# A change to a kernel

A Trainium2 kernel in raw Bass. Each change is traced through the code before it is run; then its result is given, and at the end why.

## The inputs

The reference program's inputs, by name, type and shape:

~~~text
L0_attn_x: float32 [2, 2048, 256]
L0_attn_w_qkv: float32 [768, 256]
L0_attn_w_o: float32 [256, 256]
L0_attn_w_qi: float32 [256, 256]
L0_attn_w_ki: float32 [64, 256]
L0_attn_w_wi: float32 [4, 256]
L0_ffn_cn_w1: float32 [256, 256]
L0_ffn_cn_b1: float32 [256]
L0_ffn_cn_w2: float32 [256, 128]
L0_ffn_cn_b2: float32 [128]
L0_ffn_cn_w3: float32 [128, 64]
L0_ffn_cn_b3: float32 [64]
L0_ffn_cn_w4: float32 [64, 1]
L0_ffn_cn_b4: float32 [1]
L0_ffn_gc_w1: float32 [256, 128]
L0_ffn_gc_b1: float32 [128]
L0_ffn_gc_w2: float32 [128, 64]
L0_ffn_gc_b2: float32 [64]
L0_ffn_gc_w3: float32 [64, 1]
L0_ffn_gc_b3: float32 [1]
L0_ffn_adaptive_range: float32 [1]
~~~

## The kernel

This version passes the check below. Parts that the changes do not touch are left out, as marked.

~~~python
import concourse.bass as bass
import numpy as np
from concourse import mybir
from contextlib import ExitStack
FP32 = mybir.dt.float32
BF16 = mybir.dt.bfloat16
FP8 = mybir.dt.float8e4
ALU = mybir.AluOpType
ACT = mybir.ActivationFunctionType
AX = mybir.AxisListType
B, S, D = 2, 2048, 256
H, DK = 16, 16
# ... lines 13 to 15 left out
P = 128
NT = S // P
GT = 4
GW = GT * P
NG = NT // GT
KD = D // P
QUAD = 4
NQ = H // QUAD
PW = 1024
RING = 3
PARTS = 3
Q_SLOTS = (0, 0, 0, 1, 1, 2)
K_SLOTS = (0, 1, 2, 0, 1, 0)
KR = len(Q_SLOTS) * DK
KM = KR + PARTS
VW = DK + 1
# ... lines 32 to 47 left out
def rope_tables():
    inv = (np.float32(1.0) / np.float32(10000.0) ** (np.arange(0, DK, 2, dtype=np.float32) / np.float32(DK))).astype(np.float32)
    ang = (np.arange(S, dtype=np.float32)[:, None] * inv).astype(np.float32)
# ... lines 51 to 125 left out
def prepare(nc, b, x, w, tabs, consts, keep, scratch):
    K99, V, kiT, wi = keep
    qkD, qiD = scratch
    identf, identb = consts
    with ExitStack() as ctx:
        sb = lambda n, s, d: ctx.enter_context(nc.sbuf_tensor(n, s, d))
# ... lines 132 to 136 left out
        xn = sb("xn", [P, NT, D], FP32)
        stats = sb("stats", [P, NT, 6], FP32)
        mv = sb("mv", [P, NT, 2], FP32)
        sd = sb("sd", [P, NT], FP32)
        rstd = sb("rstd", [P, NT], FP32)
        eps = sb("eps", [P, 1], FP32)
        xnT = sb("xnT", [P, KD, S], FP32)
        wqkv = sb("wqkv", [P, KD, 3 * D + HI], FP32)
# ... lines 145 to 149 left out
        t1 = sb("t1", [P, 2, 2 * D], FP32)
        t2 = sb("t2", [P, 2, 2 * D], FP32)
        rot = sb("rot", [P, 3, 2 * D], FP32)
        rem = sb("rem", [P, 3, 2 * D], FP32)
# ... lines 154 to 160 left out
        x_in = [sem(f"x_in{g}") for g in range(NG)]
        w_in, wi_in, tab_in = sem("w_in"), sem("wi_in"), sem("tab_in")
        eps_set, stats_done, mv_done, sd_done, rstd_done = (sem(n) for n in ("eps_set", "stats_done", "mv_done", "sd_done", "rstd_done"))
# ... lines 164 to 171 left out
        with nc.Block() as block:
            @block.sync
            def _(sp):
                xb = x.rearrange("(b t p) d -> b p t d", b=B, p=P)
                for g in range(NG):
                    sp.dma_start(xn[:, g * GT:(g + 1) * GT, :], xb[bass.ds(b, 1), :, g * GT:(g + 1) * GT, :].rearrange("o p t d -> (o p) t d")).then_inc(x_in[g], 16)
                sp.dma_start(wqkv[:, :, 0:3 * D], w["qkvT"].rearrange("(k p) n -> p k n", p=P)).then_inc(w_in, 16)
                sp.dma_start(wqkv[:, :, 3 * D:], w["wiT"].rearrange("(k p) n -> p k n", p=P)).then_inc(w_in, 16)
# ... lines 180 to 189 left out
                for g in range(NG):
# ... lines 191 to 196 left out
                load_keys(NG - 1)
                for g in range(NG):
                    sp.wait_ge(index_taken, 3 * (g + 1))
                    sp.dma_start(qiD[:, :, g * GW:(g + 1) * GW], qi[:, g % 2]).then_inc(qi_out[g % 2], 16)
                sp.wait_ge(k_in, 16 * len(K_SLOTS) * NG)
                for k in range(2):
                    sp.wait_ge(qi_out[k], 16 * (NG // 2))
            @block.vector
            def _(dve):
                dve.memset(eps[:], EPS).then_inc(eps_set, 1)
                for i in range(NT):
                    if i % GT == 0:
                        dve.wait_ge(x_in[i // GT], 16)
                    dve.bn_stats(out=stats[:, i, :], in_=xn[:, i, :]).then_inc(stats_done, 1)
                for i in range(NT):
                    dve.wait_ge(stats_done, i + 1)
                    dve.bn_aggr(out=mv[:, i, :], in_=stats[:, i, :]).then_inc(mv_done, 1)
                dve.wait_ge(sd_done, 1)
                dve.reciprocal(rstd[:], sd[:]).then_inc(rstd_done, 1)
                dve.wait_ge(rstd_done, 1)
                for i in range(NT):
                    dve.tensor_scalar(xn[:, i, :], xn[:, i, :], mv[:, i, 0:1], rstd[:, i:i + 1], ALU.subtract, ALU.mult).then_inc(xn_done, 1)
                dve.wait_ge(tab_in, 16 * len(tabs))
                def rope(i):
# ... lines 221 to 227 left out
                    dve.tensor_tensor(a, q, bc(cos, DK), ALU.mult).then_inc(t_done, 1)
                    dve.tensor_tensor(c[:, :, 0::2], q[:, :, 1::2], bc(nsin, DK // 2), ALU.mult).then_inc(t_done, 1)
                    dve.tensor_tensor(c[:, :, 1::2], q[:, :, 0::2], bc(sin, DK // 2), ALU.mult).then_inc(t_done, 1)
# ... lines 231 to 243 left out
            def _(pool):
                for i in range(NT + 2):
                    if i < NT:
# ... lines 247 to 250 left out
                        pool.tensor_tensor(rot[:, i % 3, :], t1[:, i % 2, :], t2[:, i % 2, :], ALU.add).then_inc(rot_done, 1)
                    if 1 <= i <= NT:
# ... lines 253 to 258 left out
                        pool.tensor_tensor(wide(rem, k), wide(rot, k), parts(k)[:, :, 0, :], ALU.subtract).then_inc(rem_done, 1)
                    if i >= 2:
# ... lines 261 to 263 left out
                        pool.tensor_tensor(parts(k)[:, :, 2, :], wide(rem, k), parts(k)[:, :, 1, :], ALU.subtract).then_inc(lo_done, 1)
            @block.scalar
            def _(act):
                act.wait_ge(mv_done, NT)
                act.wait_ge(eps_set, 1)
                act.activation(sd[:], mv[:, :, 1], ACT.Sqrt, bias=eps[:, 0:1]).then_inc(sd_done, 1)
                for i in range(NT + 2):
                    if i < NT:
                        act.wait_ge(turned, i + 1)
                        act.activation(xnT[:, :, i * P:(i + 1) * P], pT[i % 2][:], ACT.Copy).then_inc(xT_done, 1)
                    if 1 <= i <= NT:
                        k = i - 1
                        act.wait_ge(qkv_done, k + 1)
                        act.activation(V[:, k, 0:H * VW].rearrange("p (h d) -> p h d", d=VW)[:, :, 0:DK],
                                       pB[k % 2][:, 0:D].rearrange("p (h d) -> p h d", d=DK), ACT.Copy).then_inc(v_taken, 1)
                        act.activation(wi[:, k, :], pB[k % 2][:, D:D + HI], ACT.Copy).then_inc(v_taken, 1)
# ... lines 280 to 282 left out
                        act.activation(parts(k)[:, :, 0, :], wide(rot, k), ACT.Copy).then_inc(hi_done, 1)
                    if i >= 2:
                        k = i - 2
                        act.wait_ge(rem_done, k + 1)
                        act.activation(parts(k)[:, :, 1, :], wide(rem, k), ACT.Copy).then_inc(mid_done, 1)
                banks = pA + pB
                for n in range(3 * NG):
# ... lines 290 to 294 left out
                    act.activation(dst, banks[n % 4][:], ACT.Copy).then_inc(index_taken, 1)
            @block.tensor
            def _(pe):
                def turn(i):
# ... lines 299 to 301 left out
                    for k in range(KD):
                        mm = pe.transpose(pT[i % 2][:, k, :], xn[:, i, k * P:(k + 1) * P], identf[:])
                    mm.then_inc(turned, 1)
                def project(i):
# ... lines 306 to 309 left out
                    for dst, c0, c1 in ((pA, 0, 2 * D), (pB, 2 * D, 3 * D + HI)):
                        for k in range(KD):
                            mm = pe.matmul(dst[i % 2][:, 0:c1 - c0], xnT[:, k, i * P:(i + 1) * P], wqkv[:, k, c0:c1],
                                           start=(k == 0), stop=(k == KD - 1))
                    mm.then_inc(qkv_done, 1)
                def turn_parts(i):
                    pe.wait_ge(lo_done, i + 1)
                    for c in range(2):
                        if i >= 1:
                            pe.wait_ge(staged, 2 * (i - 1) + c + 1)
                        for hp in range(H // 2):
                            c0 = (c * (H // 2) + hp) * 2 * PARTS * DK
                            mm = pe.transpose(pS[c][0:2 * PARTS * DK, hp, :], split[:, i % 3, c0:c0 + 2 * PARTS * DK], identb[:])
                        mm.then_inc(split_turned, 1)
# ... lines 324 to 336 left out
                for n in range(3 * NG):
# ... lines 338 to 340 left out
                    for k in range(KD):
                        lhs = wki[:, k, :] if m == 2 else wqi[:, k, m * P:(m + 1) * P]
                        mm = pe.matmul(banks[n % 4][:], lhs, xnT[:, k, g * GW:(g + 1) * GW], start=(k == 0), stop=(k == KD - 1))
                    mm.then_inc(index_done, 1)
# ... lines 345 to 350 left out
def attention(nc, b, x, consts, keep, scratch):
    K99, V, kiT, wi = keep
    qkD, qiD, x2D = scratch
    identf, identb, hide, woT, tables = consts
# ... lines 355 to 357 left out
    with ExitStack() as ctx:
        sb = lambda n, s, d: ctx.enter_context(nc.sbuf_tensor(n, s, d))
# ... lines 360 to 366 left out
        sc = sb("sc", [P, 2, S], FP32)
        above = sb("above", [P, S], FP8)
        unread = sb("unread", [P, S], FP8)
# ... lines 370 to 395 left out
        work = sb("work", [P, S], FP32)
        bias = work[:, 0:S // 2].bitcast(BF16)
        junk = work[:, S // 2:].bitcast(BF16).rearrange("p (k w) -> p k w", k=2)
# ... lines 399 to 407 left out
        otok = sb("otok", [P, GT, D], FP32)
        otokT = relu[:, 0:2, :]
        xg = sb("xg", [P, GT, D], FP32)
# ... lines 411 to 444 left out
        with nc.Block() as block:
            @block.sync
            def _(sp):
                xb = x.rearrange("(b t p) d -> b p t d", b=B, p=P)
                x2 = x2D.rearrange("(b t p) d -> b p t d", b=B, p=P)
# ... lines 450 to 456 left out
                def store(u):
                    g, _ = st.attend(u)
                    sp.wait_ge(taken["out"], st.slot[("out", u)][1])
                    sp.dma_start(x2[bass.ds(b, 1), :, g * GT:(g + 1) * GT, :].rearrange("o p t d -> (o p) t d"), xg[:]).then_inc(x2_out, 16)
# ... lines 461 to 468 left out
                for u in range(st.n):
# ... lines 470 to 483 left out
                    if a and a[1] == NQ - 1:
                        n = st.groups.index(a[0]) + 2
                        if n < NG:
# ... lines 487 to 489 left out
                sp.wait_ge(x2_out, 16 * NG)
            @block.vector
            def _(dve):
# ... lines 493 to 497 left out
                def choose(u):
                    i, n = st.tile(u), st.width(u)
                    if i == 0:
                        dve.wait_ge(filled["mask"], u)
                        dve.memset(bias[:, 0:n], 0.0).then_inc(bias_done, 1)
# ... lines 503 to 507 left out
                    link(dve.tensor_scalar(rank[:], f[:, u % 2:u % 2 + 1], -0.5, (2 * TOPK - n) / 2, ALU.mult, ALU.add))
                    link(dve.tensor_scalar(is_rank[:], ranks, rank[:, 0:1], None, ALU.is_equal))
                    link(dve.scalar_tensor_tensor(rest, above[:, 0:n], BELOW, scores, ALU.mult, ALU.min))
# ... lines 511 to 513 left out
                    for a in range(2):
                        link(dve.tensor_tensor(picked[:, a, :], is_rank[:], best[:, a:a + RANKS], ALU.mult))
                    link(dve.tensor_reduce(last2[:], picked[:], AX.X, ALU.add))
                    dve.tensor_tensor(bad[:], last2[:, 1:2], last2[:, 0:1], ALU.is_ge).then_inc(bad_done, 1)
                    link(dve.tensor_scalar(bias[:, 0:n], scores, last2[:, 0:1], HIDE, ALU.is_lt, ALU.mult))
# ... lines 519 to 523 left out
                    with dve.If(rows > 0):
# ... lines 525 to 530 left out
                        dve.tensor_scalar(bias[:, 0:n], scores, TAKEN, HIDE, ALU.not_equal, ALU.mult).then_inc(long_way, 1)
# ... lines 532 to 534 left out
                def weigh(u, k, hp):
# ... lines 536 to 538 left out
                    for a, done in ((0, weighted), (1, taken["dot"])):
# ... lines 540 to 543 left out
                        dve.tensor_scalar(relu[:, n % 4, 0:w] if h else sc[:, u % 2, k0:k0 + w], ring[slot][:, a, 0:w], 0.0,
                                          wi[:, st.tile(u), h:h + 1], ALU.max, ALU.mult).then_inc(done, 1)
                def maximum(u, h, k):
# ... lines 547 to 552 left out
                    dve.tensor_tensor_reduce(out=junk[:, c % 2, 0:w], in0=view(key, w), in1=bias[:, k * PW:k * PW + w], scale=1.0, scalar=-3.0e38,
                                             op0=ALU.add, op1=ALU.max, accum_out=mx[:, k, h:h + 1]).then_inc(taken["max"], 1)
                def split_maxima(u):
# ... lines 556 to 560 left out
                    link(dve.tensor_scalar(mrem[:], last, -1.0, None, ALU.mult))
                    if u >= 1:
                        dve.wait_ge(m_turned, u)
                    for r in range(PARTS - 1):
                        link(dve.tensor_copy(msplit[:, r, :], mrem[:]))
                        link(dve.tensor_tensor(mrem[:], mrem[:], msplit[:, r, :], ALU.subtract))
                    dve.tensor_copy(msplit[:, PARTS - 1, :], mrem[:]).then_inc(msplit_done, 1)
                def norm(u):
# ... lines 569 to 571 left out
                    link(dve.reciprocal(rsum[:], o[:, :, :, DK]))
# ... lines 573 to 575 left out
                    for t in range(GT):
                        dve.tensor_tensor(dst[:, t], o[:, t, :, 0:DK], rsum[:, t].unsqueeze(2).to_broadcast([P, QUAD, DK]),
                                          ALU.mult).then_inc(normed, 1)
                def residual(u):
# ... lines 580 to 583 left out
                    dve.tensor_tensor(flat, view(("out", u)), flat, ALU.add).then_inc(taken["out"], 1)
# ... lines 585 to 616 left out
            def _(pool):
# ... lines 618 to 623 left out
                def set_range(u):
# ... lines 625 to 627 left out
                    link(pool.tensor_tensor(q1[:, 0:1], ab[:, 0:1], ab[:, 1:2], ALU.subtract))
                    link(pool.tensor_scalar(curve[:, 1:2], q1[:, 0:1], (n + 1 / 3) * STEP, None, ALU.mult))
                    link(pool.tensor_tensor(q1[:, 1:2], ab[:, 0:1], ab[:, 1:2], ALU.add))
                    link(pool.tensor_scalar(q1[:, 2:3], sides[:, 2:3], -SPREAD / (n - P), None, ALU.mult))
                    link(pool.tensor_scalar(curve[:, 0:1], q1[:, 1:2], -1.0, q1[:, 2:3], ALU.add, ALU.mult))
                    pool.tensor_scalar(v[:, 0:1], ab[:, 0:1], 0.5, None, ALU.subtract).then_inc(ranged, 1)
                def sum_heads(u, k, hp):
# ... lines 635 to 640 left out
                    for h in (2 * hp, 2 * hp + 1):
                        if h:
# ... lines 643 to 645 left out
                            pool.tensor_tensor(part, part, relu[:, a % 4, 0:w], ALU.add).then_inc(summed, 1)
                    if hp == HI // 2 - 1:
# ... lines 648 to 650 left out
                        link(pool.tensor_tensor(blocks, blocks, key_step.unsqueeze(1).to_broadcast([P, m, P]), ALU.add))
                        link(pool.tensor_tensor(blocks, blocks, block_step[:, k0 // P:k0 // P + m].unsqueeze(2).to_broadcast([P, m, P]), ALU.add))
# ... lines 653 to 667 left out
            def _(act):
# ... lines 669 to 678 left out
                def quad_out(u):
# ... lines 680 to 682 left out
                    act.activation(oT[:], pO[:], ACT.Copy).then_inc(oT_done, 1)
                def mask_out(u):
# ... lines 685 to 689 left out
                    act.activation(m[:, 0:i + 1, (u % GT) * P:(u % GT + 1) * P], v[:, 0:i + 1, :], ACT.Copy,
                                   scale=1.0 / HIDE, saturate=False).then_inc(taken["mask"], 1)
                def m_out(u):
# ... lines 693 to 695 left out
                    act.activation(mT[:, (u % GT) * P:(u % GT + 1) * P], pX[0:PARTS * H, :].bitcast(BF16)[:, 0:P], ACT.Copy).then_inc(mT_done, 1)
                def final(u):
# ... lines 698 to 701 left out
                    for k in range(KD):
                        act.wait_ge(ot_turned, KD * n + k + 1)
                        act.activation(otokT[:, k, :], pX[:], ACT.Copy).then_inc(otT_done, 1)
# ... lines 705 to 709 left out
                def trial(u, k):
                    if k == 0:
                        act.wait_ge(ranged, nth(u))
                    else:
                        link(act.activation(side[:], f[:, u % 2:u % 2 + 1], ACT.Sign, bias=minus_most[:, st.tile(u):st.tile(u) + 1]))
                        link(act.activation(v[:], side[:], ACT.Identity, bias=v[:, 0:1], scale=0.5 ** (k + 1)))
                    if k == TRIALS:
                        link(act.activation(v[:], v[:], ACT.Identity, bias=last_half[:, 0:1]))
                    link(act.activation(at[:], v[:], ACT.Identity, bias=curve[:, 1:2], scale=curve[:, 0:1]))
                    link(act.activation(minus_t[:], at[:], ACT.Identity, scale=v[:, 0:1]))
                def count(u, k):
# ... lines 721 to 735 left out
                    elif k == 1:
                        ins = act.activation(off, scores, ACT.Sign, bias=zero_bias[:, 0:1], accum_out=sides[:, 1:2], saturate=False)
                    elif k == 2:
                        ins = act.activation(off, scores, ACT.Abs, accum_out=sides[:, 2:3], saturate=False)
                    else:
                        ins = act.activation(above[:, 0:n] if k == COUNTS - 1 else off, scores, ACT.Sign, bias=minus_t[:, 0:1],
# ... lines 742 to 762 left out
            def _(pe):
# ... lines 764 to 772 left out
                def dots(u, k, hp):
# ... lines 774 to 777 left out
                    for a in range(2):
                        rows = slice(a * DI, (a + 1) * DI)
                        mm = pe.matmul(r[:, a, 0:w], qi[rows, u % 2, hp, :], kiT[rows, k0:k0 + w], start=True, stop=True)
                    mm.then_inc(filled["dot"], 1)
                def scores(u, j):
                    g, hq = st.attend(u)
                    c0 = max(0, j - GT * g) * P
                    for p in range(2):
                        r = slot(("exp", u, j, p))
                        for a in range(2):
                            h = hq * QUAD + 2 * p + a
                            pe.matmul(r[:, a, c0:GW], K99[:, h, j * P:(j + 1) * P], Q99[st.side(g)][:, h, c0:GW], start=True, stop=False)
                            mm = pe.matmul(r[:, a, c0:GW], hide[:], maskT[st.side(g)][:, j, c0:GW], start=False, stop=True)
                        mm.then_inc(filled["exp"], 1)
                def values(u, j):
# ... lines 793 to 798 left out
                    for q in range(QUAD):
                        h = hq * QUAD + q
                        mm = pe.matmul(pO[32 * q:32 * q + 32, c0:GW], V[:, j, h * VW:h * VW + 32], prob[:, (2 * n + q // 2) % 4, q % 2, c0:GW],
                                       start=(j == 0), stop=(j == GT * (g + 1) - 1))
                    mm.then_inc(pv_done, 1)
# ... lines 804 to 811 left out
                def turn_o(u):
# ... lines 813 to 819 left out
                    for t in range(GT):
                        mm = pe.transpose(pX[:, t * P:(t + 1) * P], oT[:, t * P:(t + 1) * P], identf[:])
                    mm.then_inc(o_turned, 1)
                def turn_mask(u):
# ... lines 824 to 826 left out
                    v = view(("mask", u)).bitcast(BF16)
                    for j in range(i + 1):
                        mm = pe.transpose(v[:, j * P:(j + 1) * P], bias[:, j * P:(j + 1) * P], identb[:])
                    mm.then_inc(filled["mask"], 1)
                def check(u):
                    pe.wait_ge(bad_done, nth(u))
                    slot(("check", u))
                    pe.matmul(view(("check", u))[0:1, 0:1], bad[:], one[:], start=True, stop=True).then_inc(filled["check"], 1)
                def max_scores(u, h, k):
                    g, t = st.groups[u // GT], u % GT
                    w = dict(st.parts(u))[k]
                    if t == 0 and h == 0 and k == 0:
                        pe.wait_ge(q_in[st.side(g)], 16 * len(Q_SLOTS) * (st.groups.index(g) // 2 + 1))
                    r = slot(("max", u, h, k))
                    for c in range(0, w, 512):
                        cw = min(512, w - c)
                        mm = pe.matmul(r[:, c // 512, 0:cw], Q99[st.side(g)][0:KR, h, t * P:(t + 1) * P], K99[0:KR, h, k * PW + c:k * PW + c + cw], start=True, stop=True)
                    mm.then_inc(filled["max"], 1)
                def turn_m(u):
                    pe.wait_ge(msplit_done, u + 1)
                    if u > GT:
                        pe.wait_ge(normed, GT * (u - GT))
                    elif u >= 1:
                        pe.wait_ge(mT_done, u)
                    if ("project",) in st.plan[u]:
                        pe.wait_ge(otT_done, KD * (st.groups.index(st.attend(u - 1)[0]) + 1))
                    pe.transpose(pX[0:PARTS * H, :].bitcast(BF16)[:, 0:P], msplit[:, :, :].rearrange("p r h -> p (r h)"), identb[:]).then_inc(m_turned, 1)
                def project(u):
                    n = st.groups.index(st.attend(u)[0])
                    pe.wait_ge(normed, GT * (u - GT + 1))
                    for k in range(KD):
                        if k:
                            pe.wait_ge(otT_done, KD * n + k)
                        for t in range(GT):
                            mm = pe.transpose(pX[:, t * P:(t + 1) * P], otok[:, t, k * P:(k + 1) * P], identf[:])
                        mm.then_inc(ot_turned, 1)
                    pe.wait_ge(otT_done, KD * (n + 1))
                    slot(("out", u))
                    v = view(("out", u))
                    for t in range(GT):
                        for k in range(KD):
                            mm = pe.matmul(v[:, t * D:(t + 1) * D], otokT[:, k, t * P:(t + 1) * P], woT[:, k, :], start=(k == 0), stop=(k == KD - 1))
                    mm.then_inc(filled["out"], 1)
                for e in st.dots(0) + st.dots(1):
                    dots(*e)
                for u in range(st.n):
                    for e in st.plan[u]:
                        if e[0] == "a":
                            chunk(u, e[1])
                        elif e[0] == "m":
                            max_scores(u, *e[1:])
                        elif e[0] == "d":
                            dots(u + 2, *e[1:])
                        elif e[0] == "project":
                            project(u - 1)
                        elif e[0] == "end":
                            values(u, GT * (st.attend(u)[0] + 1) - 1)
                        elif e[0] == "mask":
                            turn_mask(u)
                        elif e[0] == "turn_m":
                            turn_m(u)
                        elif e[0] == "check":
                            check(u)
                        elif e[0] == "turn_o":
                            turn_o(u)
                project(st.n - 1)
        clear(nc, sems)
# ... lines 894 to 899 stand in the diff
        sems = []
        def sem(n):
# ... lines 902 to 908 stand in the diff
        rstd = sb("frstd", [P, NTA], FP32)
        eps = sb("feps", [P, 1], FP32)
        hT = sb("hT", [P, KD, B * S], FP32)
        h1 = sb("h1", [P, 2, KD, GW], FP32)
        h2 = sb("h2", [P, 2, GW], FP32)
        h3 = sb("h3", [D4, 2, GW], FP32)
        th = sb("th", [P, 2, GW], FP32)
        tw = sb("tw", [P, 2, 2, GW], FP32)
        w1 = sb("w1", [P, KD, D], FP32)
        w2 = sb("w2", [P, KD, D2], FP32)
        w3 = sb("w3", [P, D4], FP32)
        w4 = sb("w4", [D4, P], FP32)
        g1 = sb("g1", [P, KD, D2], FP32)
        g2 = sb("g2", [P, D4], FP32)
        g3 = sb("g3", [D4, P], FP32)
        g3c = sb("g3c", [D4, 1], FP32)
        w4c = sb("w4c", [D4, 1], FP32)
        b1 = sb("b1", [P, KD], FP32)
        b2 = sb("b2", [P, 1], FP32)
        b3 = sb("b3", [D4, 1], FP32)
        b4 = sb("b4", [P, 1], FP32)
        c1 = sb("c1", [P, 1], FP32)
        c2 = sb("c2", [D4, 1], FP32)
        c3 = sb("c3", [P, 1], FP32)
        ar = sb("ar", [P, 1], FP32)
        half = sb("half", [P, 2], FP32)
        mean = sb("mean", [P, B, KD], FP32)
        gh1 = sb("gh1", [P, B], FP32)
        gh2 = sb("gh2", [D4, B], FP32)
        gt = sb("gt", [P, B], FP32)
        base = sb("base", [P, B], FP32)
        slope = sb("slope", [P, 1], FP32)
        pW = [ps(f"pW{k}", [P, 512], FP32) for k in range(8)]
        spare = (pW[3], pW[5], pW[7])
        x2_in = [sem(f"x2_in{g}") for g in range(NGA)]
        w_in, eps_set, stats_done, mv_done, sd_done, rstd_done = (sem(n) for n in ("fw_in", "feps_set", "fstats_done", "fmv_done", "fsd_done", "frstd_done"))
        hn_done, h_turned, hT_done, half_done, mean_done = (sem(n) for n in ("hn_done", "h_turned", "hT_done", "half_done", "mean_done"))
        gz1, gz2, gz3, ga1, ga2, ga3, coef = (sem(n) for n in ("gz1", "gz2", "gz3", "ga1", "ga2", "ga3", "coef"))
        z1, z2, z3, z4, a1, a2, a3, a4 = (sem(n) for n in ("z1", "z2", "z3", "z4", "a1", "a2", "a3", "a4"))
        c_done, tw_done, h_new, y_turned, y_done, y_out = (sem(n) for n in ("c_done", "tw_done", "h_new", "y_turned", "y_done", "y_out"))
        NC = CYCLES * NGA
        turned_at = {0: range(NG + NG // 2), 1: range(NG + NG // 2, NGA)}
        with nc.Block() as block:
            @block.sync
            def _(sp):
                x2v = x2D.rearrange("(t p) d -> p t d", p=P)
                for g in range(NGA):
                    sp.dma_start(x2[:, g * GT:(g + 1) * GT, :], x2v[:, g * GT:(g + 1) * GT, :]).then_inc(x2_in[g], 16)
                col = lambda a: a.rearrange("(p o) -> p o", o=1)
                kp = lambda a: a.rearrange("(k p) n -> p k n", p=P)
                loads = [(g1[:], kp(w["g1"])), (g2[:], w["g2"]), (g3c[:], w["g3"]), (c1[:], col(w["c1"])),
                         (c2[:], col(w["c2"])), (c3[:], w["c3"].partition_broadcast(P)), (ar[:], w["ar"].partition_broadcast(P)),
                         (b4[:], w["b4"].partition_broadcast(P)), (w1[:], kp(w["w1"])), (w2[:], kp(w["w2"])), (w3[:], w["w3"]),
                         (w4c[:], w["w4"]), (b1[:, 0:1], col(w["b1"][0:P])), (b1[:, 1:2], col(w["b1"][P:D])), (b2[:], col(w["b2"])), (b3[:], col(w["b3"]))]
                for dst, src in loads:
                    sp.dma_start(dst, src).then_inc(w_in, 16)
                ob = out.rearrange("(t p) d -> p t d", p=P)
                for g in range(NGA):
                    sp.wait_ge(y_done, GT * (g + 1))
                    sp.dma_start(ob[:, g * GT:(g + 1) * GT, :], x2[:, g * GT:(g + 1) * GT, :]).then_inc(y_out, 16)
                sp.wait_ge(y_out, 16 * NGA)
            NW = 16
            @block.vector
            def _(dve):
                dve.memset(eps[:], EPS).then_inc(eps_set, 1)
                for i in range(NTA):
                    if i % GT == 0:
                        dve.wait_ge(x2_in[i // GT], 16)
                    dve.bn_stats(out=stats[:, i, :], in_=x2[:, i, :]).then_inc(stats_done, 1)
                for i in range(NTA):
                    dve.wait_ge(stats_done, i + 1)
                    dve.bn_aggr(out=mv[:, i, :], in_=stats[:, i, :]).then_inc(mv_done, 1)
                dve.wait_ge(w_in, 16 * NW)
                dve.tensor_scalar(half[:, 0:1], b4[:], 0.5, None, ALU.mult).then_inc(half_done, 1)
                dve.tensor_scalar(half[:, 1:2], c3[:], 0.5, None, ALU.mult).then_inc(half_done, 1)
                dve.tensor_copy(w4[:], w4c[:, 0:1].to_broadcast([D4, P])).then_inc(half_done, 1)
                dve.tensor_copy(g3[:], g3c[:, 0:1].to_broadcast([D4, P])).then_inc(half_done, 1)
                dve.tensor_scalar(slope[:], ar[:], sign[:, 0:1], 0.3, ALU.mult, ALU.mult).then_inc(half_done, 1)
                dve.wait_ge(sd_done, 1)
                dve.reciprocal(rstd[:], sd[:]).then_inc(rstd_done, 1)
# ... lines 989 to 997 stand in the diff
                def coupling(b):
                    dve.wait_ge(ga3, b + 1)
                    dve.tensor_scalar(gt[:, b:b + 1], gt[:, b:b + 1], ar[:, 0:1], 0.7, ALU.mult, ALU.mult).then_inc(coef, 1)
                    dve.wait_ge(coef, 2 * b + 1)
                    dve.tensor_scalar(base[:, b:b + 1], gt[:, b:b + 1], 0.1, sign[:, 0:1], ALU.add, ALU.mult).then_inc(coef, 1)
                    dve.wait_ge(coef, 2 * b + 2)
                def outputs(g):
                    for i in range(g * GT, (g + 1) * GT):
                        dve.wait_ge(y_turned, i + 1)
                        dve.tensor_tensor(x2[:, i, :], spare[i % 3][:, 0:D], x2[:, i, :], ALU.add).then_inc(y_done, 1)
                for n in range(NC):
                    g = n % NGA
                    k = n % 2
                    cols = slice(g * GW, (g + 1) * GW)
                    if n < NGA and n % NG == 0:
                        coupling(n // NG)
                    dve.wait_ge(a4, n + 1)
                    dve.tensor_scalar(th[:, k, :], th[:, k, :], slope[:, 0:1], base[:, g // NG:g // NG + 1], ALU.mult, ALU.add).then_inc(c_done, 1)
                    dve.wait_ge(c_done, n + 1)
                    if n >= NGA:
                        dve.wait_ge(h_new, 2 * (n - NGA + 1))
                    if n >= 2:
                        dve.wait_ge(h_new, 2 * (n - 1))
                    dve.tensor_tensor(tw[:, k, 0, :], th[:, k, :], hT[:, 1, cols], ALU.mult).then_inc(tw_done, 1)
                    dve.tensor_tensor(tw[:, k, 1, :], th[:, k, :], hT[:, 0, cols], ALU.mult).then_inc(tw_done, 1)
# ... lines 1023 to 1030 stand in the diff
                act.wait_ge(mv_done, NTA)
                act.wait_ge(eps_set, 1)
                act.activation(sd[:], mv[:, :, 1], ACT.Sqrt, bias=eps[:, 0:1]).then_inc(sd_done, 1)
# ... lines 1034 to 1040 stand in the diff
                    act.wait_ge(gz2, b + 1)
                    act.activation(gh2[:, b:b + 1], pW[7][0:D4, 1:2], ACT.Gelu, bias=c2[:, 0:1]).then_inc(ga2, 1)
                    act.wait_ge(gz3, b + 1)
                    act.activation(gt[:, b:b + 1], pW[7][:, 2:3], ACT.Tanh, bias=half[:, 1:2], scale=0.5).then_inc(ga3, 1)
                for m in range(NC + 3):
                    for g in turned_at.get(m, ()):
                        take_turned(g)
                    if m == 0:
                        act.wait_ge(w_in, 16 * NW)
                        act.wait_ge(half_done, 5)
                    if m < NC:
                        n, k = m, m % 2
                        for q in range(KD):
                            act.wait_ge(z1, 2 * n + q + 1)
                            if n >= 2:
                                act.wait_ge(z2, n - 1)
                            act.activation(h1[:, k, q, :], pW[q][:], ACT.Gelu, bias=b1[:, q:q + 1]).then_inc(a1, 1)
                    if m in (1, NG):
                        global_net(m // NG)
                    if 1 <= m <= NC:
                        n = m - 1
                        k = n % 2
                        act.wait_ge(z2, n + 1)
                        if n >= 2:
                            act.wait_ge(z3, n - 1)
                        act.activation(h2[:, k, :], pW[2][:], ACT.Gelu, bias=b2[:, 0:1]).then_inc(a2, 1)
                    if 2 <= m <= NC + 1:
                        n = m - 2
                        k = n % 2
                        act.wait_ge(z3, n + 1)
                        if n >= 2:
                            act.wait_ge(z4, n - 1)
                        act.activation(h3[:, k, :], pW[4][0:D4, :], ACT.Gelu, bias=b3[:, 0:1]).then_inc(a3, 1)
                    if m >= 3:
                        n = m - 3
                        k = n % 2
                        act.wait_ge(z4, n + 1)
                        if n >= 2:
                            act.wait_ge(tw_done, 2 * (n - 1))
                        act.activation(th[:, k, :], pW[6][:], ACT.Tanh, bias=half[:, 0:1], scale=0.5).then_inc(a4, 1)
            @block.tensor
            def _(pe):
# ... lines 1083 to 1092 stand in the diff
                    for i in range(g * GT, (g + 1) * GT):
                        if i >= 3:
                            pe.wait_ge(y_done, i - 2)
                        for k in range(KD):
                            mm = pe.transpose(spare[i % 3][:, k * P:(k + 1) * P], hT[:, k, i * P:(i + 1) * P], identf[:])
                        mm.then_inc(y_turned, 1)
                def global_net(b):
                    pe.wait_ge(mean_done, b + 1)
                    for k in range(KD):
                        mm = pe.matmul(pW[7][:, 0:1], g1[:, k, :], mean[:, b, k:k + 1], start=(k == 0), stop=(k == KD - 1))
                    mm.then_inc(gz1, 1)
                    pe.wait_ge(ga1, b + 1)
# ... lines 1105 to 1111 stand in the diff
                        pe.wait_ge(w_in, 16 * NW)
                        pe.wait_ge(half_done, 5)
                    if m < NC:
                        n = m
                        cols = slice((n % NGA) * GW, (n % NGA + 1) * GW)
                        if n >= NGA:
                            pe.wait_ge(h_new, 2 * (n - NGA + 1))
                        else:
                            pe.wait_ge(hT_done, GT * (n + 1))
                        for q in range(KD):
                            if n >= 1:
                                pe.wait_ge(a1, 2 * (n - 1) + q + 1)
                            for k in range(KD):
                                mm = pe.matmul(pW[q][:], w1[:, k, q * P:(q + 1) * P], hT[:, k, cols], start=(k == 0), stop=(k == KD - 1))
                            mm.then_inc(z1, 1)
                    if m in (1, NG):
                        global_net(m // NG)
                    if 1 <= m <= NC:
                        n = m - 1
                        pe.wait_ge(a1, 2 * (n + 1))
                        if n >= 1:
                            pe.wait_ge(a2, n)
                        for k in range(KD):
                            mm = pe.matmul(pW[2][:], w2[:, k, :], h1[:, n % 2, k, :], start=(k == 0), stop=(k == KD - 1))
                        mm.then_inc(z2, 1)
                    if 2 <= m <= NC + 1:
                        n = m - 2
                        pe.wait_ge(a2, n + 1)
                        if n >= 1:
                            pe.wait_ge(a3, n)
                        pe.matmul(pW[4][0:D4, :], w3[:], h2[:, n % 2, :], start=True, stop=True).then_inc(z3, 1)
                    if 3 <= m <= NC + 2:
                        n = m - 3
                        pe.wait_ge(a3, n + 1)
# ... lines 1146 to 1153 stand in the diff
        sb = lambda n, s, d: ctx.enter_context(nc.sbuf_tensor(n, s, d))
        identf = sb("identf", [P, P], FP32)
        sign = sb("sign", [P, 1], FP32)
        x2D = nc.dram_tensor("x2_scratch", (B * S, D), FP32, kind="Internal").ap()
        attend_all(nc, x, w, tabs, ranks, x2D, identf, sign)
        feed_forward(nc, w, identf, sign, x2D, out)
def attend_all(nc, x, w, tabs, ranks, x2D, identf, sign):
    with ExitStack() as ctx:
        sb = lambda n, s, d: ctx.enter_context(nc.sbuf_tensor(n, s, d))
        K99 = sb("K99", [KM, H, S], BF16)
        V = sb("V", [P, NT, VP], FP32)
        kiT = sb("kiT", [P, S], FP32)
        wi = sb("wi", [P, NT, HI], FP32)
        identb = sb("identb", [P, P], BF16)
        hide = sb("hide", [P, P], BF16)
        woT = sb("woT", [P, KD, D], FP32)
        tables = sb("tables", [P, P + NT + RANKS + NT], FP32)
        qkD = [nc.dram_tensor(f"qk{c}_parts", (H * PARTS * DK, S), BF16, kind="Internal").ap() for c in range(2)]
        qiD = nc.dram_tensor("qi_scratch", (P, 2, S), FP32, kind="Internal").ap()
        zeroed = ctx.enter_context(nc.semaphore("zeroed"))
        const_done = ctx.enter_context(nc.semaphore("const_done"))
        ones_set = ctx.enter_context(nc.semaphore("ones_set"))
        wo_in = ctx.enter_context(nc.semaphore("wo_in"))
        with nc.sbuf_tensor("ones", [PARTS, S], BF16) as ones, nc.Block() as block:
            @block.sync
            def _(sp):
                sp.dma_start(woT[:], w["oT"].rearrange("(k p) n -> p k n", p=P)).then_inc(wo_in, 16)
                sp.dma_start(tables[:], ranks).then_inc(wo_in, 16)
                sp.wait_ge(ones_set, 2)
                for h in range(H):
                    sp.dma_start(K99[KR:KM, h, :], ones[:]).then_inc(wo_in, 16)
                sp.wait_ge(wo_in, 16 * (2 + H))
            @block.gpsimd
            def _(pool):
                pool.memset(identf[:], 0.0).then_inc(zeroed, 1)
                pool.memset(identb[:], 0.0).then_inc(zeroed, 1)
                pool.memset(sign[:], 1.0).then_inc(zeroed, 1)
                pool.memset(hide[:], 0.0).then_inc(zeroed, 1)
                pool.wait_ge(zeroed, 4)
                for m, one in ((identf, 1.0), (identb, 1.0), (hide, HIDE)):
                    pool.affine_select(out=m[:], in_=m[:], compare_op=ALU.not_equal, fill=one, base=0,
                                       pattern=[[-1, P]], channel_multiplier=1).then_inc(const_done, 1)
                pool.affine_select(out=sign[:], in_=sign[:], compare_op=ALU.is_gt, fill=-1.0, base=D // 4,
                                   pattern=[[0, 1]], channel_multiplier=-1).then_inc(const_done, 1)
                pool.wait_ge(const_done, 4)
            @block.vector
            def _(dve):
                dve.memset(V[:], 1.0).then_inc(ones_set, 1)
                dve.memset(ones[:], 1.0).then_inc(ones_set, 1)
                dve.wait_ge(ones_set, 2)
        clear(nc, [zeroed, const_done, ones_set, wo_in])
        keep = (K99, V, kiT, wi)
        with nc.Fori(0, B) as b:
            prepare(nc, b, x, w, tabs, (identf, identb), keep, (qkD, qiD))
            attention(nc, b, x, (identf, identb, hide, woT, tables), keep, (qkD, qiD, x2D))
_TURNED = {'L0_attn_w_qkv': 'qkvT', 'L0_attn_w_o': 'oT', 'L0_attn_w_qi': 'qiT', 'L0_attn_w_ki': 'kiT', 'L0_attn_w_wi': 'wiT'}
_PLAIN = {'L0_ffn_cn_w1': 'w1', 'L0_ffn_cn_b1': 'b1', 'L0_ffn_cn_w2': 'w2', 'L0_ffn_cn_b2': 'b2', 'L0_ffn_cn_w3': 'w3',
          'L0_ffn_cn_b3': 'b3', 'L0_ffn_cn_w4': 'w4', 'L0_ffn_cn_b4': 'b4', 'L0_ffn_gc_w1': 'g1', 'L0_ffn_gc_b1': 'c1',
          'L0_ffn_gc_w2': 'g2', 'L0_ffn_gc_b2': 'c2', 'L0_ffn_gc_w3': 'g3', 'L0_ffn_gc_b3': 'c3', 'L0_ffn_adaptive_range': 'ar'}
def kernel(**inputs):
    import numpy as _np
    import concourse.bacc as _bacc
    from concourse import mybir as _mybir
    from concourse.bass_utils import run_bass_kernel_spmd as _run
    nc = _bacc.Bacc("TRN2", target_bir_lowering=False, num_devices=1)
    arrays = {}
    def tensor(name, a):
# ... lines 1221 to 1224 left out
    x = tensor("x_dram", xs.reshape(B * S, D))
# ... lines 1226 to 1228 left out
    out = nc.dram_tensor("out_dram", (B * S, D), _mybir.dt.float32, kind="ExternalOutput").ap()
# ... lines 1230 to 1233 left out
~~~

## The check

Each version is built for the chip and then run in the instruction-level simulator with its race detector on. The run must end, and the outputs must be finite and agree with the reference within bounds. A version can fail by a data race, a semaphore race, a deadlock, NaN or inf, wrong values, a read of memory that it has not written, or a refusal by the build. The simulator fills memory that was never written with NaN and refuses most reads of bytes that still belong to an earlier tile.

## Change 1, to the kernel above

~~~diff
--- before.py
+++ after.py
@@ -894,6 +894,7 @@
 def feed_forward(nc, w, identf, sign, x2D, out):
     NTA, NGA = B * NT, B * NG
     D2, D4 = D // 2, D // 4
+    HN = 6
     with ExitStack() as ctx:
         sb = lambda n, s, d: ctx.enter_context(nc.sbuf_tensor(n, s, d))
         ps = lambda n, s, d: ctx.enter_context(nc.psum_tensor(n, s, d))
@@ -902,7 +903,7 @@
             sems.append(ctx.enter_context(nc.semaphore(n)))
             return sems[-1]
         x2 = sb("x2", [P, NTA, D], FP32)
-        hn = sb("hn", [P, 2, D], FP32)
+        hn = sb("hn", [P, HN, D], FP32)
         stats = sb("fstats", [P, NTA, 6], FP32)
         mv = sb("fmv", [P, NTA, 2], FP32)
         sd = sb("fsd", [P, NTA], FP32)
@@ -989,9 +990,9 @@
                 dve.wait_ge(rstd_done, 1)
                 for b in range(B):
                     for i in range(b * NT, (b + 1) * NT):
-                        if i >= 2:
-                            dve.wait_ge(h_turned, i - 1)
-                        dve.tensor_scalar(hn[:, i % 2, :], x2[:, i, :], mv[:, i, 0:1], rstd[:, i:i + 1], ALU.subtract, ALU.mult).then_inc(hn_done, 1)
+                        if i >= HN:
+                            dve.wait_ge(h_turned, i - HN + 1)
+                        dve.tensor_scalar(hn[:, i % HN, :], x2[:, i, :], mv[:, i, 0:1], rstd[:, i:i + 1], ALU.subtract, ALU.mult).then_inc(hn_done, 1)
                     dve.wait_ge(hT_done, (b + 1) * NT)
                     dve.tensor_reduce(mean[:, b, :], hT[:, :, b * S:(b + 1) * S], AX.X, ALU.add).then_inc(mean_done, 1)
                 dve.wait_ge(half_done, 5)
@@ -1023,8 +1024,9 @@
                     dve.wait_ge(tw_done, 2 * (n + 1))
                     dve.tensor_tensor(hT[:, 0, cols], hT[:, 0, cols], tw[:, k, 0, :], ALU.add).then_inc(h_new, 1)
                     dve.tensor_tensor(hT[:, 1, cols], hT[:, 1, cols], tw[:, k, 1, :], ALU.subtract).then_inc(h_new, 1)
-                    if n > NC - NGA:
-                        outputs(g - 1)
+                    if n > NC - NGA + 1:
+                        outputs(g - 2)
+                outputs(NGA - 2)
                 outputs(NGA - 1)
             @block.scalar
             def _(act):
@@ -1034,7 +1036,7 @@
                 def take_turned(g):
                     for i in range(g * GT, (g + 1) * GT):
                         act.wait_ge(h_turned, i + 1)
-                        act.activation(hT[:, :, i * P:(i + 1) * P], spare[i % 2][:, 0:D].rearrange("p (k q) -> p k q", q=P), ACT.Copy).then_inc(hT_done, 1)
+                        act.activation(hT[:, :, i * P:(i + 1) * P], spare[i % 3][:, 0:D].rearrange("p (k q) -> p k q", q=P), ACT.Copy).then_inc(hT_done, 1)
                 def global_net(b):
                     act.wait_ge(gz1, b + 1)
                     act.activation(gh1[:, b:b + 1], pW[7][:, 0:1], ACT.Gelu, bias=c1[:, 0:1], scale=1.0 / S).then_inc(ga1, 1)
@@ -1083,10 +1085,10 @@
                 def turn(g):
                     for i in range(g * GT, (g + 1) * GT):
                         pe.wait_ge(hn_done, i + 1)
-                        if i >= 2:
-                            pe.wait_ge(hT_done, i - 1)
+                        if i >= 3:
+                            pe.wait_ge(hT_done, i - 2)
                         for k in range(KD):
-                            mm = pe.transpose(spare[i % 2][:, k * P:(k + 1) * P], hn[:, i % 2, k * P:(k + 1) * P], identf[:])
+                            mm = pe.transpose(spare[i % 3][:, k * P:(k + 1) * P], hn[:, i % HN, k * P:(k + 1) * P], identf[:])
                         mm.then_inc(h_turned, 1)
                 def turn_back(g):
                     pe.wait_ge(h_new, 2 * (NC - NGA + g + 1))
@@ -1105,7 +1107,7 @@
                     pe.matmul(pW[7][0:D4, 1:2], g2[:], gh1[:, b:b + 1], start=True, stop=True).then_inc(gz2, 1)
                     pe.wait_ge(ga2, b + 1)
                     pe.matmul(pW[7][:, 2:3], g3[:], gh2[:, b:b + 1], start=True, stop=True).then_inc(gz3, 1)
-                for m in range(NC + 4):
+                for m in range(NC + 5):
                     for g in turned_at.get(m, ()):
                         turn(g)
                     if m == 0:
@@ -1146,8 +1148,8 @@
                         if n >= 1:
                             pe.wait_ge(a4, n)
                         pe.matmul(pW[6][:], w4[:], h3[:, n % 2, :], start=True, stop=True).then_inc(z4, 1)
-                    if m >= NC - NGA + 4:
-                        turn_back(m - 4 - (NC - NGA))
+                    if m >= NC - NGA + 5:
+                        turn_back(m - 5 - (NC - NGA))
         clear(nc, sems)
 def build(nc, x, w, tabs, ranks, out):
     with ExitStack() as ctx:
~~~

### Trace

1. The hunks, in order.
 - `HN = 6`: a new constant.
 - `hn` grows from 2 to 6 rows of D.
 - DVE normalisation: slot `i % HN`, wait `h_turned >= i - HN + 1`.
 - DVE main loop: `outputs` is called two groups behind, with two calls after the loop.
 - ACT `take_turned`: reads `spare[i % 3]` (pW[3], pW[5], pW[7]).
 - PE `turn`: writes `spare[i % 3]`, reads `hn[:, i % HN]`, waits `hT_done >= i - 2` for i >= 3.
 - PE loop: `range(NC + 5)`.
 - PE `turn_back`: starts at `m >= NC - NGA + 5`.

2. Constants: NT = 16, GT = 4, NG = 4, NGA = 8, NTA = 32. `turned_at` gives groups 0..5 (tiles 0..23) at m = 0 and groups 6, 7 (tiles 24..31) at m = 1.

3. `hn` ring. Tile 6 writes slot 0 after `h_turned >= 1`, so tile 0 has been transposed. Tile 20 (slot 2) needs 15, so tile 14 is done. Tile 31 (slot 1) needs 26, so tile 25 is done. PE reads slot i % 6 after `hn_done >= i + 1`. Writer and reader agree. The growth is 4 KiB per partition, and the listed buffers of this function come to roughly 105 KiB, far from the limit.

4. Can the start-up block? DVE needs `hT_done >= 16` before its first reduce. PE turns tiles 0..23 at m = 0, and ACT takes them at m = 0 before its waits on `w_in` and `half_done`. Those half_done increments precede the normalisation on DVE. Tile 31 needs `h_turned >= 26`, met at m = 1 by tile 25, which needs only `hn_done >= 26`. No cycle.

5. `spare` ring between turn and take. PE tile 3 writes pW[3] after `hT_done >= 1`, so the tile 0 copy is complete. Tile 20 writes pW[7] after `hT_done >= 18`, so tile 17, which held the bank, is read. Tile 31 (pW[5]) waits for 29, covering tile 28. Among the turns themselves the three banks are safe, and ACT reads after `h_turned >= i + 1`.

6. pW[7] has another user, however. PE `global_net` writes `pW[7][:, 0:1]`, then `pW[7][0:D4, 1:2]` and `pW[7][:, 2:3]`. Formerly the forward turns used i % 2, so only pW[3] and pW[5]. Now tiles 2, 5, ..., 26, 29 stand in pW[7], columns 0:256. Is the last one read out before `global_net` writes?

7. PE at m = 1, in order: turn(6), turn(7), the z1 matmuls of n = 1, `global_net(0)`. Last waits of turn(7): tile 29 needs `hT_done >= 27`, tile 30 needs 28, tile 31 needs 29. ACT increments `hT_done` once per tile in order, so 29 means tiles 0..28 have been copied. The copy of tile 29 is the thirtieth increment. PE has not waited for it.

8. Remaining waits before the write. For n = 1: `pe.wait_ge(hT_done, GT * (n + 1))` is 8. `pe.wait_ge(a1, 2 * (n - 1) + q + 1)` is 1 and 2; ACT makes those at m = 0, before `take_turned(6)`. `pe.wait_ge(mean_done, b + 1)` is 1; DVE makes it after `hT_done >= 16`, before normalising tile 16.

9. Could `hn_done` carry the order indirectly? PE waited for 32, and DVE's tile 31 waited for `h_turned >= 26`, a PE count, with `hT_done >= 16` behind it. Nothing there reaches 30. The z1 matmuls take time, but time on PE does not order ACT's queue.

10. So ACT's read of pW[7][:, 0:256] for tile 29 and PE's `pe.matmul(pW[7][:, 0:1], g1[:, k, :], ...)` touch the same bytes of column 0 without an ordering wait. The Trainium skill's PSUM page says that a TensorE write and a ScalarE read of one bank and quadrant at once raise a collision, with no arbitration. ACT's own `global_net(0)` comes after the copy, but its `gz1` wait holds ACT, not PE.

11. `global_net(1)` at m = 4 waits for `mean_done >= 2`, which needs `hT_done >= 32`. That one is closed.

12. Output tail. With n > NC - NGA + 1, the first call is at g = 2 with outputs(0), the last in the loop at g = 7 with outputs(5), then 6 and 7: each group once. PE's last m is NC + 4, giving turn_back(7); the first gives turn_back(0). The stage bounds `m <= NC + 2` and `m <= NC + 1` keep the two extra trips clear.

13. Could the tail block? outputs(g - 2) at DVE trip n needs turn_back(g - 2) at m = n + 3, which needs `h_new` of 2 * (n - 1), already made. PE's z4 at that m is issued for n before turn_back, so a4 for DVE's trip n does not depend on outputs. Inside a group, `y_done >= i - 2` is fed by the same outputs call. No cycle.

14. Weighing: the rings, the space and the tail hold. The one fault is the unordered reuse of pW[7] after tile 29. In the likely timing the z1 matmuls hide it and the values may come out right, but the missing order stands on every schedule, so the race detector is the forecast first failure.

Verdict before the run: it fails with a data race (chance of passing: 5 in 100).

### Result

The version failed with a data race.

~~~text
PsumBankConflict: PSUM bank conflict (core 0): PE WRITE(pW7) and the earlier Activation READ(pW7) both use PSUM bank 7, partitions 0-31, and nothing orders them: the earlier instruction is Activation instruction #2531 and engine PE is only synchronized with Activation instructions through #2530.
Prior Instruction I-12300 : ACT Activation wait:S[h_turned]>=30 out=[dt.float32@hT_set+3712:[[8192, 128], [4096, 2], [1, 128]]] in=[dt.float32@pW7_set:[[512, 128], [1, 256]], 0, 1, 0] func=ActivationFunctionType.Copy  update:S[hT_done]++1
Current Instruction I-12805 :  PE Matmult wait:S[mean_done]>=1 out=[dt.float32@pW7_set:[[512, 128], [1, 1]]] in=[dt.float32@mean_set:[[4, 128], [1, 1]], dt.float32@g1_set:[[256, 128], [1, 128]]] start_tensor_calc=True stop_tensor_calc=False tile_size=(128, 128) tile_position=(0, 0) 
~~~

## Trying a fix

Steps 7 and 10 found this fault. The Activation READ(pW7) waiting for h_turned>=30 is tile 29's copy, instruction #2531; PE is synchronized only through #2530, tile 28's. `global_net(0)` needs `hT_done` at 30 before its first write, beside the `mean_done` wait.

~~~diff
--- before.py
+++ after.py
@@ -1101,4 +1101,5 @@
                 def global_net(b):
                     pe.wait_ge(mean_done, b + 1)
+                    pe.wait_ge(hT_done, NTA - 2)
                     for k in range(KD):
                         mm = pe.matmul(pW[7][:, 0:1], g1[:, k, :], mean[:, b, k:k + 1], start=(k == 0), stop=(k == KD - 1))
~~~

`NTA - 2` is 30, the increment of the copy of tile 29, the last forward tile in pW[7]. PE has issued every turn before `global_net(0)`, and ACT takes the tiles before its `gz1` wait, so no cycle arises. For `global_net(1)` the count is already met. No space or semaphore is added. The remaining risk is a second fault in the later tail, where `turn_back` reuses pW[7]; the `h_new` and `a1` waits seem to order it. Chance of passing: 93 in 100.

The patched version passed the check.

The run confirms that the added wait orders tile 29's copy before `global_net(0)`, and that no second fault shows in the check; the patched version was not run on a chip. The patch cures the fault. The value 30 is the least that covers that copy, so it orders only what the shared bank needs and takes back no part of the change. No hunk was tested alone, so none is proven by itself. The try's remark on the tail rests on `CYCLES`, which stands in a left-out line. If it is above 1, `h_new` alone orders ACT's last `global_net` read before `turn_back`, through `ga3` and `coupling(1)`.

## Why change 1 failed

A ring's reuse wait orders the ring's next write of a bank, and what the same engine issues later, after an earlier read. It does not cover the ring's last read there. A second writer of that bank must be ordered after that read, by a wait of its own or by one that implies it, as `mean_done >= 2` does for `global_net(1)`. The rule follows from reusing one PSUM bank across engines that run independently. Before the change `i % 2` kept the forward turns in pW[3] and pW[5], so `global_net` needed no such wait.

On a chip harm is possible: the Trainium skill's PSUM page says a TensorE write and a ScalarE read of one bank and quadrant at once raise a collision and give wrong reads. Whether they would overlap in time is not run.

The trace in hindsight. Step 7 decided it, with steps 8 to 10, which hold. Step 4's "needs only `hn_done >= 26`" leaves out tile 25's `hT_done >= 23`, which ACT meets at m = 0, so its conclusion stands. Step 13 is wrong that `a4` for DVE's trip n does not depend on `outputs`. For g >= 3, PE issues that z4 after `turn_back(g - 3)`, whose fourth tile needs a `y_done` from `outputs(g - 3)`. DVE makes that call in trip n - 1, so there is still no cycle. Also, only the fourth tile's `y_done` wait in a group is fed by the same `outputs` call; the first three are fed by earlier groups. Recounted: 29 % 3 = 2 selects pW[7], and `hn` grows by 4 rows of 1 KiB. Step 11 is borne out by the code, since `mean_done >= 2` follows `hT_done >= 32`. The patched version keeps the ring of six, the ring of three and the `outputs` tail, and its pass agrees with steps 3, 5, 12 and 13 without proving them singly. Step 14's remark that timing probably hides the overlap is a guess, not run.

To carry over. When a PSUM ring gains a bank that another stage also uses, check that the other stage's first write is ordered, directly or through other waits, after the last ring read of that bank; the ring's own wait, running three tiles behind, does not cover the final tiles.
